# A change to a kernel

A Trainium2 kernel in raw Bass. Each change is traced through the code before it is run; then its result is given, and at the end why.

## The inputs

From the reference program:

~~~python
kernel_name = 'mk_macaron_d1_jaxref_r4_67c260'
~~~

The reference program's inputs, by name, type and shape:

~~~text
L0_attn_x: float32 [8, 1024, 256]
L0_attn_ln_g: float32 [256]
L0_attn_ln_b: float32 [256]
L0_attn_h1_w1: float32 [256, 1024]
L0_attn_h1_b1: float32 [1024]
L0_attn_h1_w2: float32 [1024, 256]
L0_attn_h1_b2: float32 [256]
L0_attn_h2_w1: float32 [256, 1024]
L0_attn_h2_b1: float32 [1024]
L0_attn_h2_w2: float32 [1024, 256]
L0_attn_h2_b2: float32 [256]
L0_attn_fm_w1: float32 [256, 1024]
L0_attn_fm_b1: float32 [1024]
L0_attn_fm_w2: float32 [1024, 256]
L0_attn_fm_b2: float32 [256]
L0_ffn_rms_w: float32 [256]
L0_ffn_gate_w: float32 [64, 256]
L0_ffn_w13: float32 [64, 256, 256]
L0_ffn_w2: float32 [64, 128, 256]
L0_ffn_sw_gate: float32 [256, 128]
L0_ffn_sw_up: float32 [256, 128]
L0_ffn_sw_down: float32 [128, 256]
~~~

## The kernel

This version passes the check below. Parts that the changes do not touch are left out, as marked.

~~~python
from contextlib import ExitStack
import concourse.bass as bass
import numpy as np
from concourse import mybir
fp32 = mybir.dt.float32
bf16 = mybir.dt.bfloat16
u32 = mybir.dt.uint32
ALU = mybir.AluOpType
ACT = mybir.ActivationFunctionType
AX = mybir.AxisListType
ds = bass.ds
P = 128
D = 256
KD = D // P
# ... lines 15 to 18 left out
GROUPS = TILES // GT
GW = GT * P
EXPERTS, INNER, CAP = 64, 128, 256
# ... lines 22 to 26 left out
        self.eng, self.sem, self.passed = eng, sem, passed
# ... lines 28 to 42 left out
    eng.wait_ge(sem, value)
    eng.sem_inc(passed, 1)
def keep_turning(pe, out, zeros, times):
    for _ in range(times):
        pe.matmul(out, zeros[:, 0:P], zeros[:, :], start=True, stop=True)
def rows(ap, g, tiles=GT):
    v = ap.rearrange("(g t p) n -> g p t n", t=tiles, p=P)
    return v[ds(g, 1), :, :, :].rearrange("a p t n -> p (a t) n")
class Semaphores:
    def __init__(self, nc, outer):
        self.nc, self.outer = nc, outer
        self.free, self.taken, self.spent, self.late, self.made = [], [], [], [], 0
    def take(self, gathers, late):
        if late:
            handle = self.spent.pop()
            self.late.append(handle)
            self.taken.append(handle)
            return handle
        if gathers:
            self.made += 1
            return self.outer.enter_context(self.nc.semaphore(f"gathers{self.made}"))
        if self.free:
            handle = self.free.pop()
        else:
            self.made += 1
            handle = self.outer.enter_context(self.nc.semaphore(f"signal{self.made}"))
        self.taken.append(handle)
        return handle
    def next_stage(self, pool):
        numbers = sorted(handle.num for handle in self.spent + self.late)
        while numbers:
            n = 1
            while n < len(numbers) and numbers[n] == numbers[0] + n:
                n += 1
            pool.sem_clear(range(numbers[0], numbers[0] + n))
            numbers = numbers[n:]
        self.free, self.spent, self.late = self.free + self.spent, [], []
    def end_stage(self):
        self.spent, self.taken = self.taken, []
    def keep(self):
        self.taken = []
class Kit:
    def __init__(self, nc, ctx, outer, tag):
        self.nc, self.ctx, self.outer, self.tag = nc, ctx, outer, tag
    def sb(self, name, shape, dt=fp32):
        return self.ctx.enter_context(self.nc.sbuf_tensor(f"{self.tag}_{name}", shape, dt))
    def ps(self, name, shape, dt=fp32):
        return self.ctx.enter_context(self.nc.psum_tensor(f"{self.tag}_{name}", shape, dt))
    def sem(self, name, gathers=False, late=False):
        return self.outer.take(gathers, late)
class Early:
    N, GATHERED = 4, 2
    def __init__(self, nc, kit, w):
        self.w, at = w, nc.sbuf_top - 5 * 4096
        def tiles(name, shape):
            nonlocal at
            out = []
            for s in range(self.N):
                out.append(nc.alloc_sbuf_tensor_at(f"early_{name}{s}", shape, fp32, offset=at))
                at += 4 * int(np.prod(shape[1:]))
            return out
        self.xg, self.w13, self.w2 = tiles("xg", [P, CH, D]), tiles("w13", [P, KD, 2 * INNER]), tiles("w2", [P, D])
        self.rows_loaded = [kit.sem(f"rows_loaded{s}", gathers=True) for s in range(self.N)]
        self.weights_loaded = kit.sem("weights_loaded")
    def load_weights(self, sp):
        for e in range(self.N):
            sp.dma_start(self.w13[e][:, :, :], self.w["w13"][e, :, :].rearrange("(p k) f -> p k f", k=KD)).then_inc(self.weights_loaded, 16)
            sp.dma_start(self.w2[e][:, :], self.w["w2"][e, :, :]).then_inc(self.weights_loaded, 16)
def dispatch(nc, outer, tag, consts, routing, x, w, xn_d, base_d, home, early):
    RX, RN, RB, F = 6, 4, 5, 2
    with ExitStack() as ctx:
        kit = Kit(nc, ctx, outer, tag)
        sb, ps, sem = kit.sb, kit.ps, kit.sem
        gate, rms_w = home.gate, home.rms_w
        sw_gate, sw_up = sb("sw_gate", [P, KD, INNER]), sb("sw_up", [P, KD, INNER])
        sw_down = sb("sw_down", [P, D])
        gate_rows = sb("gate_rows", [EXPERTS, D])
        x_in = [sb(f"x_in{s}", [P, GT, D]) for s in range(RX)]
# ... lines 121 to 126 stand in the diff
        mean_var = [sb(f"mean_var{s}", [P, GT, 2]) for s in range(F)]
        under, root = [[sb(f"{name}{s}", [P, 2, GT]) for s in range(F)] for name in ("under", "root")]
        c = [sb(f"c_{s}", [P, GT]) for s in range(F)]
        signed_mean, shift = [[sb(f"{name}{s}", [P, 2, GT]) for s in range(F)] for name in ("signed_mean", "shift")]
        top8 = [sb(f"top8_{s}", [P, GT, 8]) for s in range(F)]
        top8_at = [sb(f"top8_at{s}", [P, GT, 8], u32) for s in range(F)]
        chosen = [sb(f"chosen{s}", [P, 2, GT, EXPERTS], bf16) for s in range(F)]
        either = [sb(f"either{s}", [P, GT, EXPERTS], bf16) for s in range(F)]
        before = [sb(f"before{s}", [P, GT, EXPERTS], bf16) for s in range(F)]
        place_in = sb("place_in", [P, 2, GT, EXPERTS])
        at_place = [sb(f"at_place{s}", [P, 2, GT, CAP], bf16) for s in range(F)]
        token_of = [sb(f"token_of{s}", [P, 2, GT, 2, EXPERTS], bf16) for s in range(F)]
        expert_all, place_all = sb("expert_all", [P, 2, TILES]), sb("place_all", [P, 2, TILES])
        gap_all, late = sb("gap_all", [P, TILES]), sb("late", [P, 2, TILES])
        slot_f = sb("slot_f", [P, 2, TILES])
        list_parts = sb("list_parts", [P, CH, 2, EXPERTS])
        list_f = sb("list_f", [P, CH, EXPERTS])
        ps_t = [ps(f"ps_t{k}", [P, GW]) for k in range(KD)]
        ps_logits = ps_t[0][:, 0:GT * EXPERTS].rearrange("p (t e) -> p t e", t=GT)
        ps_place = ps("ps_place", [P, GT, EXPERTS])
        ps_gate, ps_up = ps("ps_gate", [P, GW]), ps("ps_up", [P, GW])
        ps_down = [ps(f"ps_down{k}", [P, 2, D]) for k in range(2)]
        ps_list = ps("ps_list", [P, CH, 2, EXPERTS])
        ps_list_flat = ps_list[:, :, :, :].rearrange("p c a e -> p (c a e)")
        rows_w, gate_turned, gate_ready = sem("rows_w"), sem("gate_turned"), sem("gate_ready")
        sw_loaded = sem("sw_loaded")
        x_loaded = [sem(f"x_loaded{s}") for s in range(RX)]
        xn_stored, base_stored = [sem(f"xn_stored{s}") for s in range(RN)], [sem(f"base_stored{s}") for s in range(RB)]
        bn_done, aggr_done, under_ready, rooted, signed, scales_ready = sem("bn_done"), sem("aggr_done"), sem("under_ready"), sem("rooted"), sem("signed"), sem("scales_ready")
        based, normed, weighed = sem("based"), sem("normed"), sem("weighed")
        turned, xn_t_ready = sem("turned"), sem("xn_t_ready")
        logits_ready, max_done, index_done = sem("logits_ready"), sem("max_done"), sem("index_done")
        gate_ready_up, silu_ready, hidden_ready = sem("gate_ready_up"), sem("silu_ready"), sem("hidden_ready")
        expert_done, chosen_done, either_ready = sem("expert_done"), sem("chosen_done"), sem("either_ready")
        counted, carried = sem("counted"), sem("carried")
        places_ready, place_in_done, place_ready = sem("places_ready"), sem("place_in_done"), sem("place_ready")
# ... lines 163 to 168 stand in the diff
        def _(sp):
            def load_x(g):
                if g >= RX:
                    sp.wait_ge(normed, g - RX + 1)
                sp.dma_start(x_in[g % RX][:, :, :], rows(x, g)).then_inc(x_loaded[g % RX], 16)
            def store_xn(g):
                sp.wait_ge(weighed, g + 1)
                sp.dma_start(rows(xn_d, g), xn[g % RN][:, :, :]).then_inc(xn_stored[g % RN], 16)
            def store_base(g):
                sp.wait_ge(half_added, g + 1)
                sp.wait_ge(base_ready, g + 1)
                sp.dma_start(rows(base_d, g), base[g % RB][:, :, :]).then_inc(base_stored[g % RB], 16)
            load_x(0)
            sp.dma_start(rms_w[:, :], w["rms_w"].partition_broadcast(P)).then_inc(rows_w, 16)
            sp.dma_start(gate_rows[:, :], w["gate_w"]).then_inc(rows_w, 16)
            load_x(1)
            sp.dma_start(sw_gate[:, :, :], w["sw_gate"].rearrange("(k p) n -> p k n", p=P)).then_inc(sw_loaded, 16)
            sp.dma_start(sw_up[:, :, :], w["sw_up"].rearrange("(k p) n -> p k n", p=P)).then_inc(sw_loaded, 16)
            sp.dma_start(sw_down[:, :], w["sw_down"]).then_inc(sw_loaded, 16)
            for g in range(2, RX):
                load_x(g)
            home.load(sp)
            for g in range(GROUPS):
                store_xn(g)
                if g + RX < GROUPS:
                    load_x(g + RX)
                if g >= 2:
                    store_base(g - 2)
                if g == GROUPS // 2:
                    early.load_weights(sp)
            store_base(GROUPS - 2)
            store_base(GROUPS - 1)
            for s in range(RN):
                sp.wait_ge(xn_stored[s], 16 * len(range(s, GROUPS, RN)))
            for s in range(RB):
                sp.wait_ge(base_stored[s], 16 * len(range(s, GROUPS, RB)))
        @block.gpsimd
        def _(pool):
            outer.next_stage(pool)
            def roots(g):
                pool.wait_ge(under_ready, 2 * (g + 1))
                if g >= F:
                    pool.wait_ge(normed, g - F + 1)
                mean = mean_var[g % F][:, :, 0].unsqueeze(1).broadcast_to([P, 2, GT])
                pool.tensor_tensor(signed_mean[g % F][:, :, :], mean, consts["signs"][:, :].rearrange("p (a t) -> p a t", a=2), ALU.mult).then_inc(signed, 1)
                pool.tensor_tensor(root[g % F][:, :, :], under[g % F][:, :, :], consts["minus_half"][:, :].rearrange("p (a t) -> p a t", a=2), ALU.pow).then_inc(rooted, 1)
            def scales(g):
                s = g % F
                pool.wait_ge(rooted, g + 1)
                pool.wait_ge(signed, g + 1)
                pool.tensor_scalar(c[s][:, :], root[s][:, 0, :], 0.5, 1.0, ALU.mult, ALU.add).then_inc(scales_ready, 1)
                pool.tensor_tensor(shift[s][:, :, :], signed_mean[s][:, :, :], root[s][:, :, :], ALU.mult).then_inc(scales_ready, 1)
            def weigh(g):
# ... lines 222 to 227 stand in the diff
                for t in range(1, GT):
                    if t > 1:
                        pool.wait_ge(counted, 3 * g + t - 1)
                    pool.tensor_tensor(now[:, t, :], now[:, t - 1, :], masks[:, t - 1, :], ALU.add).then_inc(counted, 1)
                pool.wait_ge(counted, 3 * g + 3)
                if g >= 1:
                    pool.wait_ge(places_ready, g)
                pool.tensor_tensor(before[(g + 1) % F][:, 0, :], now[:, GT - 1, :], masks[:, GT - 1, :], ALU.add).then_inc(carried, 1)
            pool.memset(before[0][:, 0, :], 0.0).then_inc(carried, 1)
            pool.wait_ge(rows_w, 16 * 2)
            roots(0)
            scales(0)
            roots(1)
            scales(1)
            weigh(0)
# ... lines 243 to 251 stand in the diff
                if g + 2 < GROUPS:
                    weigh(g + 2)
            for s in range(RN):
                pool.wait_ge(xn_stored[s], 16 * len(range(s, GROUPS, RN)))
            pool.wait_ge(finished, 3)
            for e in range(early.GATHERED):
                for part in range(CH):
                    pool.indirect_dma_start(
                        out=early.xg[e][:, part, :], out_offset=None, in_=xn_d,
                        in_offset=bass.IndirectOffsetOnAxis(ap=routing["lists"][:, e, part:part + 1], axis=0),
                    ).then_inc(early.rows_loaded[e], 16)
        @block.scalar
        def _(act):
            def normalise(g):
                s = g % F
                act.wait_ge(scales_ready, 2 * (g + 1))
                if g >= RB:
                    act.wait_ge(base_stored[g % RB], 16 * (g // RB))
                for t in range(GT):
                    act.activation(base[g % RB][:, t, :], x_in[g % RX][:, t, :], ACT.Identity, bias=shift[s][:, 0, t:t + 1], scale=c[s][:, t:t + 1]).then_inc(based, 1)
                if g >= RN:
                    act.wait_ge(xn_stored[g % RN], 16 * (g // RN))
                    act.wait_ge(turned, g - RN + 1)
                for t in range(GT):
                    last = act.activation(xn[g % RN][:, t, :], x_in[g % RX][:, t, :], ACT.Identity, bias=shift[s][:, 1, t:t + 1], scale=root[s][:, 1, t:t + 1])
                last.then_inc(normed, 1)
            def copy_turned(g):
# ... lines 279 to 287 stand in the diff
                    act.wait_ge(hidden_ready, g - F + 1)
                act.activation(silu[g % F][:, :], ps_gate[:, :], ACT.Silu).then_inc(silu_ready, 1)
            def tokens(g):
                s = g % F
                act.wait_ge(chosen_done, g + 1)
                if g >= F:
                    act.wait_ge(lists_added, g - F + 1)
                act.activation(token_of[s][:, :, :, 0, :], chosen[s][:, :, :, :], ACT.Copy, scale=consts["partition"][:, 0:1]).then_inc(token_ready, 1)
                for t in range(GT):
                    last = act.activation(token_of[s][:, :, t, 1, :], chosen[s][:, :, t, :], ACT.Copy, scale=float(g * GT + t))
                last.then_inc(token_ready, 1)
            normalise(0)
            act.wait_ge(gate_turned, 1)
# ... lines 301 to 306 stand in the diff
                if g + 1 < GROUPS:
                    copy_turned(g + 1)
                tokens(g)
                if g + 3 < GROUPS:
                    normalise(g + 3)
            act.wait_ge(gap_ready, GROUPS)
            act.activation(gap_all[:, :], gap_all[:, :], ACT.Exp).then_inc(exp_ready, 1)
        @block.vector
        def _(dve):
            def statistics(g):
                s = g % F
                dve.wait_ge(x_loaded[g % RX], 16 * (g // RX + 1))
                if g >= F:
                    dve.wait_ge(scales_ready, 2 * (g - F + 1))
                for t in range(GT):
                    dve.bn_stats(stats[s][:, t, :], x_in[g % RX][:, t, :]).then_inc(bn_done, 1)
                for t in range(GT):
                    dve.wait_ge(bn_done, GT * g + t + 1)
                    dve.bn_aggr(mean_var[s][:, t, :], stats[s][:, t, :]).then_inc(aggr_done, 1)
            def variances(g):
                s = g % F
                var = mean_var[s][:, :, 1]
                dve.wait_ge(aggr_done, GT * (g + 1))
                if g >= F:
                    dve.wait_ge(rooted, g - F + 1)
                dve.tensor_scalar(under[s][:, 0, :], var, LN_EPS, None, ALU.add).then_inc(under_ready, 1)
                dve.tensor_scalar(under[s][:, 1, :], var, 1.0 + RMS_EPS, LN_EPS * RMS_EPS, ALU.mult, ALU.add).then_inc(under_ready, 1)
            def choose(g):
                s, full, now = g % F, [P, 2, GT, EXPERTS], slice(g * GT, (g + 1) * GT)
                dve.wait_ge(logits_ready, g + 1)
                for t in range(GT):
                    dve.max(top8[s][:, t, :], ps_logits[:, t, :]).then_inc(max_done, 1)
                for t in range(GT):
                    dve.wait_ge(max_done, GT * g + t + 1)
                    dve.max_index(top8_at[s][:, t, :], top8[s][:, t, :], ps_logits[:, t, :]).then_inc(index_done, 1)
                dve.tensor_tensor(gap_all[:, now], top8[s][:, :, 1], top8[s][:, :, 0], ALU.subtract).then_inc(gap_ready, 1)
                dve.wait_ge(index_done, GT * (g + 1))
                dve.tensor_copy(expert_all[:, :, now], top8_at[s][:, :, 0:2].rearrange("p t k -> p k t")).then_inc(expert_done, 1)
                if g >= F:
                    dve.wait_ge(token_ready, 2 * (g - F + 1))
                    dve.wait_ge(place_in_done, g - F + 1)
                    dve.wait_ge(places_ready, g - F + 1)
                    dve.wait_ge(carried, g - F + 2)
                dve.wait_ge(expert_done, g + 1)
                dve.tensor_tensor(
                    chosen[s][:, :, :, :], iota_e[:, :].unsqueeze(1).unsqueeze(1).broadcast_to(full),
                    expert_all[:, :, now].unsqueeze(3).broadcast_to(full), ALU.is_equal).then_inc(chosen_done, 1)
                dve.wait_ge(chosen_done, g + 1)
                dve.tensor_tensor(either[s][:, :, :], chosen[s][:, 0, :, :], chosen[s][:, 1, :, :], ALU.add).then_inc(either_ready, 1)
            def places_at(g):
                dve.wait_ge(place_ready, g + 1)
                if g >= F:
                    dve.wait_ge(lists_added, g - F + 1)
                for k in range(2):
                    for t in range(GT):
                        last = dve.tensor_scalar(at_place[g % F][:, k, t, :], iota_c[:, :], place_all[:, k, g * GT + t:g * GT + t + 1], None, ALU.is_equal)
                last.then_inc(at_place_ready, 1)
            def shared_hidden(g):
                dve.wait_ge(silu_ready, g + 1)
                if g >= F:
                    dve.wait_ge(down_ready, g - F + 1)
                dve.tensor_tensor(hidden[g % F][:, :], silu[g % F][:, :], ps_up[:, :], ALU.mult).then_inc(hidden_ready, 1)
            def places(g):
                s, full = g % F, [P, 2, GT, EXPERTS]
                dve.wait_ge(places_ready, g + 1)
                dve.tensor_tensor(place_in[:, :, :, :], chosen[s][:, :, :, :], ps_place[:, :, :].unsqueeze(1).broadcast_to(full), ALU.mult).then_inc(place_in_done, 1)
                dve.wait_ge(place_in_done, g + 1)
                dve.tensor_reduce(place_all[:, :, g * GT:(g + 1) * GT], place_in[:, :, :, :], AX.X, ALU.add).then_inc(place_ready, 1)
            def add_shared(g):
                dve.wait_ge(based, GT * (g + 1))
                dve.wait_ge(down_ready, g + 1)
                rows_b = base[g % RB]
                dve.scalar_tensor_tensor(rows_b[:, 0:2, :], ps_down[0][:, :, :], 0.5, rows_b[:, 0:2, :], ALU.mult, ALU.add).then_inc(half_added, 1)
                dve.scalar_tensor_tensor(rows_b[:, 2:4, :], ps_down[1][:, :, :], 0.5, rows_b[:, 2:4, :], ALU.mult, ALU.add).then_inc(base_ready, 1)
            for g in range(2):
                statistics(g)
# ... lines 383 to 388 stand in the diff
                    statistics(g + 3)
                    variances(g + 3)
                if g:
                    places_at(g - 1)
                shared_hidden(g)
                if g == GROUPS - 1:
                    add_shared(g - 1)
                places(g)
                if 0 < g < GROUPS - 1:
                    add_shared(g - 1)
            places_at(GROUPS - 1)
            add_shared(GROUPS - 1)
            steps = 0
            def step(ins):
                nonlocal steps
                steps += 1
                ins.then_inc(finished, 1)
                dve.wait_ge(finished, steps)
            dve.wait_ge(lists_added, GROUPS + 1)
            step(dve.tensor_copy(list_parts[:, :, :, :], ps_list[:, :, :, :]))
            step(dve.scalar_tensor_tensor(list_f[:, :, :], list_parts[:, :, 1, :], float(P), list_parts[:, :, 0, :], ALU.mult, ALU.add))
            step(dve.tensor_copy(routing["lists"][:, :, :], list_f[:, :, :].rearrange("p c e -> p e c")))
            dve.wait_ge(place_ready, GROUPS)
            dve.wait_ge(expert_done, GROUPS)
            step(dve.tensor_scalar(late[:, :, :], place_all[:, :, :], float(CAP), float(2 * SLOTS), ALU.is_ge, ALU.mult))
            step(dve.scalar_tensor_tensor(slot_f[:, :, :], expert_all[:, :, :], float(CAP), place_all[:, :, :], ALU.mult, ALU.add))
            step(dve.tensor_tensor(slot_f[:, :, :], slot_f[:, :, :], late[:, :, :], ALU.add))
            step(dve.tensor_scalar(slot_f[:, :, :], slot_f[:, :, :], float(SLOTS), None, ALU.min))
            step(dve.tensor_copy(routing["slots"][:, :, :], slot_f[:, :, :].rearrange("p k t -> p t k")))
            dve.wait_ge(exp_ready, 1)
            step(dve.tensor_scalar(late[:, 0, :], gap_all[:, :], 1.0, None, ALU.add))
            step(dve.reciprocal(late[:, 0, :], late[:, 0, :]))
            step(dve.tensor_scalar(routing["halves"][:, :, 0], late[:, 0, :], 0.5, None, ALU.mult))
            step(dve.tensor_tensor(routing["halves"][:, :, 1], routing["halves"][:, :, 0], gap_all[:, :], ALU.mult))
        @block.tensor
        def _(pe):
            zeros = consts["zeros"]
            def turn(g):
                pe.wait_ge(weighed, g + 1)
                if g:
                    pe.wait_ge(index_done, GT * g)
                for k in range(KD):
                    for t in range(GT):
                        last = pe.transpose(ps_t[k][:, t * P:(t + 1) * P], xn[g % RN][:, t, k * P:(k + 1) * P], consts["eye"][:, :])
                last.then_inc(turned, 1)
            def router(g):
                pe.wait_ge(xn_t_ready, g + 1)
                for t in range(GT):
                    for k in range(KD):
                        last = pe.matmul(ps_logits[:, t, :], xn_t[g % F][:, k, t * P:(t + 1) * P], gate[:, k, :], start=(k == 0), stop=(k == KD - 1))
                last.then_inc(logits_ready, 1)
# ... lines 440 to 448 stand in the diff
                if g:
                    pe.wait_ge(half_added, g)
                    pe.wait_ge(base_ready, g)
                for t in range(GT):
                    last = pe.matmul(ps_down[t // 2][:, t % 2, :], hidden[g % F][:, t * P:(t + 1) * P], sw_down[:, :], start=True, stop=True)
                last.then_inc(down_ready, 1)
            def places(g):
                pe.wait_ge(either_ready, g + 1)
                pe.wait_ge(counted, 3 * (g + 1))
                if g:
                    pe.wait_ge(place_in_done, g)
                for t in range(GT):
                    pe.matmul(ps_place[:, t, :], consts["earlier"][:, :], either[g % F][:, t, :], start=True, stop=False)
                    last = pe.matmul(ps_place[:, t, :], consts["ones"][:, :], before[g % F][:, t, :], start=False, stop=True)
                last.then_inc(places_ready, 1)
            def lists(g):
                pe.wait_ge(at_place_ready, g + 1)
                pe.wait_ge(token_ready, 2 * (g + 1))
                for k in range(2):
                    for t in range(GT):
                        for c in range(CH):
                            last = pe.matmul(
                                ps_list[:, c, :, :], at_place[g % F][:, k, t, c::CH], token_of[g % F][:, k, t, :, :],
                                start=False, stop=False, skip_group_check=True)
                last.then_inc(lists_added, 1)
            pe.wait_ge(rows_w, 16 * 2)
            for k in range(KD):
                last = pe.transpose(ps_t[0][:, k * EXPERTS:(k + 1) * EXPERTS], gate_rows[:, k * P:(k + 1) * P], consts["eye"][0:EXPERTS, 0:EXPERTS])
            last.then_inc(gate_turned, 1)
            pe.matmul(ps_list_flat, zeros[:, 0:P], zeros[:, :], start=True, stop=False)
            pe.wait_ge(gate_ready, 1)
            turn(0)
            pe.wait_ge(sw_loaded, 16 * 3)
            for g in range(GROUPS):
                router(g)
                gate_up(g)
                if g + 1 < GROUPS:
                    turn(g + 1)
                if g:
                    down(g - 1)
                if g >= 2:
                    lists(g - 2)
                places(g)
            lists(GROUPS - 2)
            down(GROUPS - 1)
            lists(GROUPS - 1)
            pe.matmul(ps_list_flat, zeros[:, 0:P], zeros[:, :], start=False, stop=True).then_inc(lists_added, 1)
def experts(nc, outer, tag, consts, routing, w, xn_d, y_d, home, early):
    R, F, X = 4, 2, 3
    fr = mybir.dt.float32r
    with ExitStack() as ctx:
        kit = Kit(nc, ctx, outer, tag)
        sb, ps, sem = kit.sb, kit.ps, kit.sem
        w13, w2, xg = early.w13, early.w2, early.xg
        w13_hi, w13_lo = [[sb(f"w13_{part}{s}", [P, KD, 2 * INNER], fr) for s in range(F)] for part in ("hi", "lo")]
        x_hi, x_lo = [[sb(f"x_{part}{s}", [P, KD, CAP], fr) for s in range(X)] for part in ("hi", "lo")]
        silu = [sb(f"silu{s}", [P, CAP]) for s in range(F)]
        hidden = [sb(f"hidden{s}", [P, CAP]) for s in range(F)]
        y = [sb(f"y{s}", [P, CH, D]) for s in range(R)]
        zero_row = sb("zero_row", [1, D])
        ps_t = [ps(f"ps_t{s}", [P, KD, CAP]) for s in range(F)]
        ps_gu = [ps(f"ps_gu{s}", [P, 2, CAP]) for s in range(F)]
        ps_y = [ps(f"ps_y{s}", [P, CH, D]) for s in range(F)]
        w13_loaded = [sem(f"w13_loaded{s}") for s in range(R)]
        w2_loaded = [sem(f"w2_loaded{s}") for s in range(R)]
        rows_loaded, weights_loaded = early.rows_loaded, early.weights_loaded
        y_stored = [sem(f"y_stored{s}") for s in range(R)]
        routing["gathered"] = rows_loaded
        zero_filled, zero_stored = sem("zero_filled"), sem("zero_stored")
        turned, x_rounded, x_split = sem("turned"), sem("x_rounded"), sem("x_split")
        w_rounded, w_split = sem("w_rounded"), sem("w_split")
        gate_up_ready, silu_ready, hidden_ready = sem("gate_up_ready"), sem("silu_ready"), sem("hidden_ready")
        y_ready, y_copied = sem("y_ready"), sem("y_copied")
        block = ctx.enter_context(nc.Block())
        @block.sync
        def _(sp):
            def load_w13(e):
                if e >= R:
                    sp.wait_ge(w_split, e - R + 1)
# ... lines 528 to 561 left out
        def _(act):
            def round_weights(e):
# ... lines 564 to 569 left out
                act.activation(w13_hi[e % F][:, :, :], w13[e % R][:, :, :], ACT.Copy).then_inc(w_rounded, 1)
            def round_rows(e):
# ... lines 572 to 574 left out
                act.activation(x_hi[e % X][:, :, :], ps_t[e % F][:, :, :], ACT.Copy).then_inc(x_rounded, 1)
# ... lines 576 to 580 left out
            def copy_y(e):
# ... lines 582 to 584 left out
                act.activation(y[e % R][:, :, :], ps_y[e % F][:, :, :], ACT.Copy).then_inc(y_copied, 1)
# ... lines 586 to 607 left out
        def _(dve):
            def split_weights(e):
# ... lines 610 to 612 left out
                dve.tensor_tensor(w13_lo[e % F][:, :, :], w13[e % R][:, :, :], w13_hi[e % F][:, :, :].bitcast(fp32), ALU.subtract).then_inc(w_split, 1)
            def split_rows(e):
# ... lines 615 to 617 left out
                dve.tensor_tensor(x_lo[e % X][:, :, :], ps_t[e % F][:, :, :], x_hi[e % X][:, :, :].bitcast(fp32), ALU.subtract).then_inc(x_split, 1)
# ... lines 619 to 631 left out
            for e in range(EXPERTS):
# ... lines 633 to 638 left out
                if home and e % 8 == 7 and e // 8 < 6:
                    home.subtract(dve, e // 8)
        @block.tensor
        def _(pe):
            def turn(e):
# ... lines 644 to 646 left out
                for k in range(KD):
                    for c in range(CH):
                        last = pe.transpose(ps_t[e % F][:, k, c * P:(c + 1) * P], xg[e % R][:, c, k::KD], consts["eye"][:, :])
                last.then_inc(turned, 1)
            def gate_up(e):
# ... lines 652 to 655 left out
                terms = ((w13_hi, x_hi), (w13_lo, x_hi), (w13_hi, x_lo))
                for half in range(2):
                    n = 0
                    for k in range(KD):
                        for wt, xt in terms:
                            last = pe.matmul(ps_gu[e % F][:, half, :], wt[e % F][:, k, half * INNER:(half + 1) * INNER], xt[e % X][:, k, :], start=(n == 0), stop=(n == 2 * len(terms) - 1))
# ... lines 662 to 684 left out
class Home:
# ... lines 686 to 688 left out
        sb, sem = self.kit.sb, self.kit.sem
# ... lines 690 to 696 left out
    def load(self, sp):
# ... lines 698 to 702 left out
        for s, name in enumerate(("h1", "h2", "fm")):
            sp.dma_start(self.b1[:, s, :], w[name + "_b1"].rearrange("(c p) -> p c", p=P), allow_slow_non_contiguous=True).then_inc(self.b_loaded, 16)
        for s, name in enumerate(("h1", "h2")):
# ... lines 706 to 709 left out
    def make_weights(self):
        fr = mybir.dt.float32r
        self.weights_at = -(-self.kit.nc.sbuf_base // 32) * 32
        self.w1 = [[self.kit.sb(f"w1_{m}_{part}", [P, KD, 1024], fr) for part in "hl"] for m in range(3)]
        self.w2 = [[self.kit.sb(f"w2_{m}_{part}", [P, 1024 // P, D], fr) for part in "hl"] for m in range(3)]
    def part(self, n, p):
        return (self.w1, self.w2)[n % 2][n // 2][p][:, :, :].rearrange("p a b -> p (a b)")
    def round(self, act, n):
        act.wait_ge(self.loaded[n], 16)
        act.activation(self.part(n, 0), self.room[:, n, :], ACT.Copy).then_inc(self.rounded, 1)
    def subtract(self, dve, n):
        dve.wait_ge(self.rounded, n + 1)
        dve.tensor_tensor(self.part(n, 1), self.room[:, n, :], self.part(n, 0).bitcast(fp32), ALU.subtract).then_inc(self.split, 1)
def attention_to_end(nc, outer, tag, consts, routing, home, w, base_d, y_d, base1_d, xs_d, meta_d, y2_d, out):
    fr = mybir.dt.float32r
# ... lines 725 to 740 left out
        for bank in banks:
# ... lines 742 to 766 left out
    with ExitStack() as ctx:
        kit = Kit(nc, ctx, outer, tag)
        sb, ps, sem = kit.sb, kit.ps, kit.sem
# ... lines 770 to 772 left out
        n_t = [sb(f"n_t_{part}", [P, KD, GW], fr) for part in "hl"]
        m_t = [sb(f"m_t_{part}", [P, KD, GW], fr) for part in "hl"]
        gelu = [sb(f"gelu{s}", [P, GW]) for s in range(GELUS)]
        hid_pair = [sb(f"hid{s}", [P, 2, GW], fr) for s in range(PARTS)]
        hid = [[pair[:, part, :] for part in range(2)] for pair in hid_pair]
        over_hid = [nc.alloc_sbuf_tensor_at(f"final_total{11 + s}", [P, GT, D], fp32, offset=nc.sbuf_base - 2 * 4 * 2 * GW + s * 4 * 2 * GW) for s in range(2)]
# ... lines 779 to 796 left out
        xn_t = w2_rows[:, :, :].rearrange("p t d -> p (t d)").rearrange("p (k n) -> p k n", k=KD)
# ... lines 798 to 804 left out
        before, carry = sb("before", [P, GT - 1, EXPERTS], bf16), [sb(f"carry{s}", [P, EXPERTS], bf16) for s in range(2)]
# ... lines 806 to 808 left out
        ring = [ps(f"ring{s}", [P, GW]) for s in range(RING)]
        acc = [ps(f"acc{s}", [P, GW]) for s in range(3)]
        work = [ps(f"work{s}", [P, GW]) for s in range(2)]
# ... lines 812 to 815 left out
        WR, YR, OR, EF, EX = 8, 8, 8, 2, 3
# ... lines 817 to 825 left out
        ps_t = [ring[s][:, :].rearrange("p (k n) -> p k n", k=KD) for s in range(EF)]
# ... lines 827 to 835 left out
        sw_gate, sw_up, sw_down = over("sw_gate", [P, KD, INNER]), over("sw_up", [P, KD, INNER]), over("sw_down", [P, D])
# ... lines 837 to 845 left out
        xf_t = [over(f"xf_t{s}", [P, KD, GW]) for s in range(FF)]
        f_silu, f_hidden = [[over(f"{name}{s}", [P, GW]) for s in range(FF)] for name in ("silu", "hidden")]
# ... lines 848 to 891 left out
        sw_loaded, total_loaded = sem("sw_loaded"), [sem(f"total_loaded{s}") for s in range(10)]
# ... lines 893 to 923 left out
        def _(sp):
# ... lines 925 to 990 left out
            sp.dma_start(sw_gate[:, :, :], w["sw_gate"].rearrange("(k p) n -> p k n", p=P)).then_inc(sw_loaded, 16)
            sp.dma_start(sw_up[:, :, :], w["sw_up"].rearrange("(k p) n -> p k n", p=P)).then_inc(sw_loaded, 16)
            sp.dma_start(sw_down[:, :], w["sw_down"]).then_inc(sw_loaded, 16)
# ... lines 994 to 1037 left out
        def _(pool):
# ... lines 1039 to 1113 left out
            def mask(j):
                for c in range(2):
                    pool.wait_ge(scores_out, 2 * j + c + 1)
                    for lo in (0, CW):
                        tile = scores[:, c, lo:lo + P]
# ... lines 1119 to 1184 left out
        def _(act):
            act.activation(table_in[:, :], consts["partition"][:, :], ACT.Gelu)
            def turned_hi(j, what, dst, ready):
                for k in range(KD):
                    act.wait_ge(work_full[k], work_use(k, j, what) + 1)
                    act.activation(dst[0][:, k, :], work[k][:, :], ACT.Copy).then_inc(ready, 1)
# ... lines 1191 to 1214 left out
            def copy_turned(j):
                for k in range(KD):
                    act.wait_ge(work_full[k], work_use(k, j, TURN_X) + 1)
                    act.activation(xn_t[:, k, :], work[k][:, :], ACT.Copy).then_inc(x_turned, 1)
            def copy_scores(j):
                if j >= 2:
                    act.wait_ge(place_ready, j - 1)
                for c in range(2):
                    act.wait_ge(work_full[c], work_use(c, j, SCORES) + 1)
                    act.activation(scores[:, c, :], work[c][:, 0:CW + P], ACT.Copy).then_inc(scores_out, 1)
# ... lines 1225 to 1261 left out
            def f_copy_turned(g):
                if over_by(g):
                    act.wait_ge(f_gate_up_ready, over_by(g))
                for k in range(KD):
                    act.wait_ge(f_turned, g + 1)
                    act.activation(xf_t[slot(g)][:, k, :], f_turned_in(g)[k][:, :], ACT.Copy).then_inc(xf_t_ready, 1)
# ... lines 1268 to 1272 left out
            def weigh_shared(wt):
                for k in range(KD):
                    act.activation(wt[:, k, :], wt[:, k, :], ACT.Copy, scale=home.rms_column[:, k:k + 1]).then_inc(sw_weighed, 1)
            normalise(HALVES - 2)
            turned_hi(HALVES, TURN_M, m_t, m_hi)
            for c in range(FC):
# ... lines 1279 to 1281 left out
                if c == 2:
                    act.wait_ge(sw_loaded, 16 * 3)
                    weigh_shared(sw_gate)
                    weigh_shared(sw_up)
# ... lines 1286 to 1290 left out
            def round_weights(e):
# ... lines 1292 to 1294 left out
                act.activation(w13_hi[e % EF], e_w13[e % WR], ACT.Copy).then_inc(we_rounded, 1)
            def round_rows(e):
# ... lines 1297 to 1299 left out
                act.activation(x_hi[e % EX], ps_t[e % EF], ACT.Copy).then_inc(xe_rounded, 1)
# ... lines 1301 to 1305 left out
            def copy_y(e):
# ... lines 1307 to 1309 left out
                act.activation(y[e % OR], ps_y[e % EF], ACT.Copy).then_inc(y_copied, 1)
# ... lines 1311 to 1352 left out
            def weigh_rows(first, last):
                for g in range(first, last):
# ... lines 1355 to 1357 left out
                    for k in range(2):
                        act.activation(y_rows[g % FY][:, k, t, :], y_rows[g % FY][:, k, t, :], ACT.Copy, scale=halves[:, k, i:i + 1]).then_inc(odds_ready, 1)
# ... lines 1360 to 1378 left out
        def _(dve):
# ... lines 1380 to 1422 left out
            def choose(j):
# ... lines 1424 to 1431 left out
                dve.tensor_tensor(gap_all[:, h * GT:(h + 1) * GT], top8[:, :, 1], top8[:, :, 0], ALU.subtract).then_inc(gap_done, 1)
# ... lines 1433 to 1451 left out
            def slots(h):
# ... lines 1453 to 1458 left out
                dve.tensor_scalar(spare_half[:, :, :], lane[:, :, :], 0.5, (SLOTS + h * GW) / 2, ALU.mult, ALU.add).then_inc(slot_step, 1)
                dve.tensor_scalar(row_id[h % 2][:, :, :], lane[:, :, :], float(h * GW), None, ALU.add).then_inc(slot_step, 1)
# ... lines 1461 to 1480 left out
            def make_z(j):
# ... lines 1482 to 1484 left out
                for t in range(GT):
                    dve.tensor_scalar(z_of(j)[:, t, :], x1_of(j)[:, t, :], x_mv[:, t, 0:1], x_r1[:, t:t + 1], ALU.subtract, ALU.mult).then_inc(z_ready, 1)
            def n_first(j):
# ... lines 1488 to 1490 left out
                for t in range(GT):
                    dve.scalar_tensor_tensor(n_of(j)[:, t, :], x1_of(j)[:, t, :], x_mv[:, t, 0:1], g_row[:, :], ALU.subtract, ALU.mult).then_inc(n_ready, 1)
# ... lines 1493 to 1501 left out
            def residual_first(j):
                dve.wait_ge(u_scales, j + 1)
                for t in range(GT):
                    dve.scalar_tensor_tensor(t_rows[:, t, :], t_rows[:, t, :], u_mv[:, t, 0:1], g_row[:, :], ALU.subtract, ALU.mult).then_inc(t_step, 1)
# ... lines 1506 to 1513 left out
            def m_first(j):
                dve.wait_ge(p_scales, j + 1)
                for t in range(GT):
                    dve.scalar_tensor_tensor(t_rows[:, t, :], t_rows[:, t, :], p_mv[:, t, 0:1], g_row[:, :], ALU.subtract, ALU.mult).then_inc(t_step, 1)
# ... lines 1518 to 1521 left out
            def turned_lo(j, what, dst, hi_count, hi_sem, ready):
                for k in range(KD):
                    dve.wait_ge(hi_sem, hi_count + k + 1)
                    dve.tensor_tensor(dst[1][:, k, :], work[k][:, :], dst[0][:, k, :].bitcast(fp32), ALU.subtract).then_inc(ready, 1)
            def rest(j, pos):
# ... lines 1527 to 1530 left out
                dve.tensor_tensor(hid[n % PARTS][1][:, :], gelu[n % GELUS][:, :], hid[n % PARTS][0][:, :].bitcast(fp32), ALU.subtract).then_inc(hid_ready, 1)
# ... lines 1532 to 1639 left out
            def first_centred(t):
                dve.wait_ge(x_stats, 2 * t + 2)
                dve.scalar_tensor_tensor(n_of(0)[:, t, :], x1_of(0)[:, t, :], x_mv[:, t, 0:1], g_row[:, :], ALU.subtract, ALU.mult).then_inc(n_ready, 1)
# ... lines 1643 to 1669 left out
            def scale_rows(first, last, steps, scaled):
# ... lines 1671 to 1679 left out
                dve.tensor_tensor(f_shift[:, now], b, f_work[:, now], ALU.subtract).then_inc(f_scaled, 1)
# ... lines 1681 to 1704 left out
            def f_add_rows(g, part, rows_first):
                xs, ys, tiles = total_of(g), y_rows[g % FY], (2 * part, 2 * part + 1) if part == 0 or g == GROUPS - 1 else (2 * part,)
# ... lines 1707 to 1709 left out
                else:
                    dve.wait_ge(f_shared, 2 * g + part + 1)
# ... lines 1712 to 1731 left out
            def split_weights(e):
# ... lines 1733 to 1735 left out
                dve.tensor_tensor(w13_lo[e % EF], e_w13[e % WR], w13_hi[e % EF].bitcast(fp32), ALU.subtract).then_inc(we_split, 1)
            def split_rows(e):
# ... lines 1738 to 1740 left out
                dve.tensor_tensor(x_lo[e % EX], ps_t[e % EF], x_hi[e % EX].bitcast(fp32), ALU.subtract).then_inc(xe_split, 1)
# ... lines 1742 to 1799 left out
        def _(pe):
# ... lines 1801 to 1822 left out
            def down(j, pos, m=None):
# ... lines 1824 to 1827 left out
                if m == FM:
                    for t in range(GT):
# ... lines 1830 to 1832 left out
                        for q, (wp, xp) in enumerate(TERMS):
# ... lines 1834 to 1837 left out
                else:
                    for k in range(KD):
# ... lines 1840 to 1842 left out
                        for q, (wp, xp) in enumerate(TERMS):
# ... lines 1844 to 1857 left out
            def router(j):
                pe.wait_ge(x_turned, KD * (j - 1))
                for t in range(GT):
                    for k in range(KD):
                        last = pe.matmul(work[0][:, t * EXPERTS:(t + 1) * EXPERTS], xn_t[:, k, t * P:(t + 1) * P], gate[:, k, :], start=(k == 0), stop=(k == KD - 1))
# ... lines 1863 to 1872 left out
            def score_tiles(j):
                pe.wait_ge(acc_free, bank_use(j, H2, 1) + 1)
                for c in range(2):
# ... lines 1876 to 1881 left out
                    for lo, width, s in ((0, CW, 2 * c), (CW, P, 2 * c + 1)):
                        for k in range(KD):
                            last = pe.matmul(work[c][:, lo:lo + width], proj[:, 1, k, s * P:(s + 1) * P], proj[:, 0, k, 2 * (c + 1) * P - width:2 * (c + 1) * P], start=(k == 0), stop=(k == KD - 1))
# ... lines 1885 to 1999 left out
            def f_gate_up(g):
# ... lines 2001 to 2003 left out
                for wt, dst in ((sw_gate, f_gate[slot(g)]), (sw_up, f_up[slot(g)])):
                    for k in range(KD):
                        last = pe.matmul(dst[:, :], wt[:, k, :], xf_t[slot(g)][:, k, :], start=(k == 0), stop=(k == KD - 1))
# ... lines 2007 to 2017 left out
            pe.wait_ge(sw_loaded, 16 * 3)
# ... lines 2019 to 2034 left out
            def turn_slots(e):
# ... lines 2036 to 2038 left out
                for k in range(KD):
                    for c in range(CH):
                        last = pe.transpose(ps_t[e % EF][:, k, c * P:(c + 1) * P], xg[e % YR][:, c, k::KD], consts["eye"][:, :])
                last.then_inc(slots_turned, 1)
            def gate_up(e):
# ... lines 2044 to 2047 left out
                terms = ((w13_hi, x_hi), (w13_lo, x_hi), (w13_hi, x_lo))
                for half in range(2):
                    n = 0
                    for k in range(KD):
                        for wt, xt in terms:
                            last = pe.matmul(ps_gu[e % EF][:, half, :], wt[e % EF][:, k, half * INNER:(half + 1) * INNER], xt[e % EX][:, k, :], start=(n == 0), stop=(n == 2 * len(terms) - 1))
# ... lines 2054 to 2096 left out
    sb = kit.sb
# ... lines 2098 to 2154 left out
_FFN = ["rms_w", "gate_w", "w13", "w2", "sw_gate", "sw_up", "sw_down"]
# ... lines 2156 to 2173 left out
~~~

## The check

Each version is built for the chip and then run in the instruction-level simulator with its race detector on. The run must end, and the outputs must be finite and agree with the reference within bounds. A version can fail by a data race, a semaphore race, a deadlock, NaN or inf, wrong values, a read of memory that it has not written, or a refusal by the build. The simulator fills memory that was never written with NaN and refuses most reads of bytes that still belong to an earlier tile.

## Change 1, to the kernel above

~~~diff
--- before.py
+++ after.py
@@ -121,6 +121,9 @@
         xn = [sb(f"xn{s}", [P, GT, D]) for s in range(RN)]
         base = [sb(f"base{s}", [P, GT, D]) for s in range(RB)]
         xn_t = [sb(f"xn_t{s}", [P, KD, GW]) for s in range(F)]
+        fr = mybir.dt.float32r
+        t_hi, t_lo = [[sb(f"t_{part}{s}", [P, KD, GW], fr) for s in range(F)] for part in ("hi", "lo")]
+        sw_hi, sw_lo = [[sb(f"sw_{part}{s}", [P, KD, INNER], fr) for s in range(2)] for part in ("hi", "lo")]
         silu = [sb(f"silu{s}", [P, GW]) for s in range(F)]
         hidden = [sb(f"hidden{s}", [P, GW]) for s in range(F)]
         stats = [sb(f"stats{s}", [P, GT, 6]) for s in range(F)]
@@ -163,6 +166,7 @@
         at_place_ready, token_ready, lists_added = sem("at_place_ready"), sem("token_ready"), sem("lists_added")
         down_ready, half_added, base_ready = sem("down_ready"), sem("half_added"), sem("base_ready")
         exp_ready, gap_ready, finished = sem("exp_ready"), sem("gap_ready"), sem("finished")
+        t_rounded, t_split, sw_rounded, sw_split = sem("t_rounded"), sem("t_split"), sem("sw_rounded"), sem("sw_split")
         iota_e, iota_c = consts["iota_e"], consts["iota_c"]
         block = ctx.enter_context(nc.Block())
         @block.sync
@@ -222,6 +226,11 @@
                 pool.wait_ge(normed, g + 1)
                 rows_n = xn[g % RN][:, :, :]
                 pool.tensor_tensor(rows_n, rows_n, rms_w[:, :].unsqueeze(1).broadcast_to([P, GT, D]), ALU.mult).then_inc(weighed, 1)
+            def split_turned(g):
+                pool.wait_ge(t_rounded, g + 1)
+                if g >= F:
+                    pool.wait_ge(gate_ready_up, g - F + 1)
+                pool.tensor_tensor(t_lo[g % F][:, :, :], xn_t[g % F][:, :, :], t_hi[g % F][:, :, :].bitcast(fp32), ALU.subtract).then_inc(t_split, 1)
             def counts(g):
                 now, masks = before[g % F], either[g % F]
                 pool.wait_ge(either_ready, g + 1)
@@ -243,9 +252,12 @@
             roots(2)
             scales(2)
             weigh(1)
+            split_turned(0)
             for g in range(GROUPS):
                 pool.wait_ge(carried, g + 1)
                 counts(g)
+                if g + 1 < GROUPS:
+                    split_turned(g + 1)
                 if g + 3 < GROUPS:
                     roots(g + 3)
                     scales(g + 3)
@@ -279,9 +291,13 @@
                 act.wait_ge(turned, g + 1)
                 if g >= F:
                     act.wait_ge(gate_ready_up, g - F + 1)
+                    act.wait_ge(t_split, g - F + 1)
                 for k in range(KD):
                     last = act.activation(xn_t[g % F][:, k, :], ps_t[k][:, :], ACT.Copy)
                 last.then_inc(xn_t_ready, 1)
+                for k in range(KD):
+                    last = act.activation(t_hi[g % F][:, k, :], ps_t[k][:, :], ACT.Copy)
+                last.then_inc(t_rounded, 1)
             def silu_of(g):
                 act.wait_ge(gate_ready_up, g + 1)
                 if g >= F:
@@ -301,6 +317,9 @@
             act.activation(gate[:, :, :], ps_t[0][:, 0:KD * EXPERTS].rearrange("p (k e) -> p k e", k=KD), ACT.Copy).then_inc(gate_ready, 1)
             normalise(1)
             copy_turned(0)
+            act.wait_ge(sw_loaded, 16 * 3)
+            for a, wt in enumerate((sw_gate, sw_up)):
+                act.activation(sw_hi[a][:, :, :], wt[:, :, :], ACT.Copy).then_inc(sw_rounded, 1)
             normalise(2)
             for g in range(GROUPS):
                 silu_of(g)
@@ -383,6 +402,9 @@
                 variances(g)
             statistics(2)
             variances(2)
+            for a, wt in enumerate((sw_gate, sw_up)):
+                dve.wait_ge(sw_rounded, a + 1)
+                dve.tensor_tensor(sw_lo[a][:, :, :], wt[:, :, :], sw_hi[a][:, :, :].bitcast(fp32), ALU.subtract).then_inc(sw_split, 1)
             for g in range(GROUPS):
                 choose(g)
                 if g + 3 < GROUPS:
@@ -440,9 +462,13 @@
             def gate_up(g):
                 if g:
                     pe.wait_ge(hidden_ready, g)
-                for wt, out in ((sw_gate, ps_gate), (sw_up, ps_up)):
-                    for k in range(KD):
-                        last = pe.matmul(out[:, :], wt[:, k, :], xn_t[g % F][:, k, :], start=(k == 0), stop=(k == KD - 1))
+                pe.wait_ge(sw_split, 2)
+                pe.wait_ge(t_split, g + 1)
+                for a, out in enumerate((ps_gate, ps_up)):
+                    terms = ((sw_hi[a], t_hi), (sw_lo[a], t_hi), (sw_hi[a], t_lo))
+                    for n in range(KD * len(terms)):
+                        k, (wt, xt) = n % KD, terms[n // KD]
+                        last = pe.matmul(out[:, :], wt[:, k, :], xt[g % F][:, k, :], start=(n == 0), stop=(n == KD * len(terms) - 1))
                 last.then_inc(gate_ready_up, 1)
             def down(g):
                 pe.wait_ge(hidden_ready, g + 1)
~~~

### Trace

1. The hunks in order.
 - Hunk 1 adds SBUF `t_hi`, `t_lo` (2 slots each, [P, KD, GW] float32r) and `sw_hi`, `sw_lo` (2 each, [P, KD, INNER] float32r).
 - Hunk 2 takes semaphores `t_rounded`, `t_split`, `sw_rounded`, `sw_split`.
 - Hunk 3 adds the Pool function `split_turned(g)`: `xn_t - t_hi` into `t_lo`.
 - Hunk 4 calls it before the loop for 0, and after `counts(g)` for g+1.
 - Hunk 5 adds to ACT `copy_turned` a wait on `t_split` and a second pair of reads of `ps_t[k]` into `t_hi`, counted by `t_rounded`.
 - Hunk 6 adds ACT rounding of `sw_gate`, `sw_up`.
 - Hunk 7 adds DVE subtraction into `sw_lo`.
 - Hunk 8 makes PE `gate_up` six matmuls per bank from the split operands, behind `sw_split` and `t_split`.

2. Space. The slices `[:, 2:4, :]` of `ps_down` and the one-bank `ps_t` [P, GW] give GT = 4, GW = 512. Added: 4 × 2·512·4 = 16384 bytes, and 4 × 2·128·4 = 4096 bytes, 20480 in all per partition. The large printed tiles of the stage come to about 100 KiB before the change, and `early` takes 20480. The size of `home` and the constants stand in lines left out, so the total cannot be formed. Nothing printed shows an overflow.

3. Operands. Does Pool touch PSUM? `split_turned` reads `xn_t` and `t_hi` and writes `t_lo`, all from `sb`, so the rule that GpSimd has no PSUM access is kept. The matmuls pair float32r with float32r, [128,128] against [128,512], into one 2 KiB bank. Each new tile has a writer before its reader: `t_hi` by ACT, `t_lo` by Pool, `sw_hi` by ACT after `act.wait_ge(sw_loaded, 16 * 3)`, `sw_lo` by DVE after `sw_rounded`. Whether Pool rounds a float32r output well is not something the Trainium skill says; that stays open but no printed line faults it.

4. Accumulation in `gate_up`. For n = 0..5, k = 0,1,0,1,0,1 and the terms are 0,0,1,1,2,2. `start` holds at n = 0 only, `stop` at n = 5. Each bank gets one group of six, gate first and then up, in different banks. The sum is hi·hi + lo·hi + hi·lo, as in `experts`. Correct.

5. Slot reuse. Could `copy_turned(2)` overwrite slot 0 while it is read? `t_hi[0]` is read by PE `gate_up(0)` (wait `gate_ready_up` 1) and Pool `split_turned(0)` (wait `t_split` 1). `xn_t[0]` is read by `router(0)`, ahead of `gate_up(0)` on PE, where matmuls complete in program order, and by Pool, under the same `t_split` wait. `t_lo[0]` is rewritten by `split_turned(2)` behind `gate_ready_up` ≥ 1. These close for every g.

6. Deadlock at the start. DVE stops at `dve.wait_ge(sw_rounded, a + 1)` after `variances(2)`. ACT reaches that rounding after `normalise(0)`, `normalise(1)` and `copy_turned(0)`. `copy_turned(0)` needs `turned` 1, which needs `weighed` 1, from Pool `weigh(0)`, which stands after `scales(1)` and needs from DVE only statistics and variances 0 and 1, already issued by DVE. No need runs back to DVE's `choose(0)`, since `turn(0)` has no `index_done` wait. Pool's `split_turned(0)` needs `t_rounded` 1, from that same `copy_turned(0)`. It passes.

7. Deadlock in the loop, at g = 3. Pool after `counts(3)` waits `t_rounded` 5, from `copy_turned(4)`, which ACT issues after `silu_of(3)`. That needs `gate_ready_up` 4; `gate_up(3)` needs `t_split` 4, given in Pool's trip 2. `turn(4)` needs `weighed` 5, from `weigh(4)` in Pool's trip 2, and `index_done` 16 from `choose(3)`. `counts(3)` needs `either_ready` 4 from the same `choose(3)`. No cycle. At the last trip `if g + 1 < GROUPS` drops the call, and the total of `t_split` is GROUPS, as `gate_up` needs.

8. The PSUM source of the new reads. `ps_t[0]` is more than a transpose target: `ps_logits = ps_t[0][:, 0:GT * EXPERTS]`, its first 256 columns, is the router's output. In `copy_turned` ACT issues, in order: copy of `ps_t[0]` into `xn_t`; copy of `ps_t[1]` into `xn_t` with `last.then_inc(xn_t_ready, 1)`; then the new `act.activation(t_hi[g % F][:, k, :], ps_t[k][:, :], ACT.Copy)` for k = 0 and 1 with `t_rounded`.
 Who waits for those last two before writing `ps_t[0]`? `router(g)` opens with `pe.wait_ge(xn_t_ready, g + 1)` and has no other wait. Its matmuls write `ps_logits[:, t, :]` with `start=(k == 0)`.

9. Run at g = 0. PE has done `turn(0)` and waited on `sw_loaded` 48. `xn_t_ready` becomes 1 when the second `xn_t` copy ends. From then on PE may write columns 0..255 of `ps_t[0]`, while ACT is still to read all 512 columns of `ps_t[0]` into `t_hi[0][:, 0, :]`. Could a later wait order them? `t_split` stands in `gate_up`, after `router` on PE, so it comes too late. Does `sw_loaded` help? It counts DMAs of the shared weights, not ACT. Nothing puts the `t_hi` read before the router's write, nor the write before the read. At g = 1 and the last g the waits are the same shape.

10. The consequence. This is an unordered read and write of the same bytes, and of one bank by two engines; the Trainium skill's PSUM page says that TensorE writing and ScalarE reading the same bank and quadrant at once is a collision with no arbitration. If the write wins, `t_hi` holds logits. The old kernel had no read of `ps_t` after `xn_t_ready`, so its router wait was enough.

11. The remaining writer of `ps_t`. `turn(g + 1)` follows `gate_up(g)` on PE, which waited `t_split` g+1; Pool raised that only after `t_rounded` g+1, after both `t_hi` copies. So the next transpose is ordered, and the second bank `ps_t[1]` has no unordered writer.

12. `gate` is copied from `ps_t[0]` before `turn(0)` behind `gate_ready`, unchanged. The `sw_hi` rounding has a single count to 2 and `sw_split` likewise; each new semaphore is incremented by one engine only. No semaphore race shows.

13. Weighing. Steps 8 and 9 show a missing order on every trip, first at g = 0, independent of timing as a dependency; a detector of unordered accesses should meet it before any final comparison. Wrong values would be its effect, ranked behind. The open space total and the Pool float32r output are lesser doubts. The forecast is a data race in `ps_t[0]` between ACT's `t_hi` copy and the router's matmuls.

Verdict before the run: it fails with a data race (chance of passing: 4 in 100).

### Result

The version failed with a data race.

~~~text
PsumBankConflict: PSUM bank conflict (core 0): PE WRITE(dispatch0_ps_t0) and the earlier Activation READ(dispatch0_ps_t0) both use PSUM bank 0, partitions 0-31, and nothing orders them: the earlier instruction is Activation instruction #20 and engine PE is only synchronized with Activation instructions through #19.
Prior Instruction I-647 : ACT Activation out=[dt.float32r@dispatch0_t_hi0_set:[[1024, 128], [1, 512]]] in=[dt.float32@dispatch0_ps_t0_set:[[512, 128], [1, 512]], 0, 1, 0] func=ActivationFunctionType.Copy 
Current Instruction I-2118 :  PE Matmult wait:S[signal46]>=1 out=[dt.float32@dispatch0_ps_t0_set:[[512, 128], [1, 64]]] in=[dt.float32@home_gate_set:[[128, 128], [1, 64]], dt.float32@dispatch0_xn_t0_set:[[1024, 128], [1, 128]]] start_tensor_calc=True stop_tensor_calc=False tile_size=(128, 128) tile_position=(0, 0) 
~~~

## Trying a fix

Steps 8 and 9 found this fault. Activation #20, I-647, is the `t_hi` read of `ps_t[0]`; PE's I-2118 is the first `router` matmul at g = 0, synchronized only through #19, the last `xn_t` copy. `router` must wait for `t_rounded`; keeping both reads in PSUM preserves the split.

~~~diff
--- before.py
+++ after.py
@@ -456,4 +456,5 @@
             def router(g):
                 pe.wait_ge(xn_t_ready, g + 1)
+                pe.wait_ge(t_rounded, g + 1)
                 for t in range(GT):
                     for k in range(KD):
~~~

`t_rounded` reaches g + 1 only after both `t_hi` copies, so the router's write follows every ACT read of `ps_t`. ACT needs nothing from `router(g)` to finish `copy_turned(g)`, so no cycle arises; the next increment needs `turn(g + 1)`, which stands after this wait. No space is added. A fault hidden behind the first remains possible, chiefly Pool's float32r output or the values, but the printed waits around the new tiles close. Chance of passing: 87 in 100.

The patched version passed the check.

The run confirms that the patched version builds and passes; it was not run on a chip. The patch cures the fault: the `t_hi` reads now come before the router's writes. It orders slightly more than the fault needs, because `router(g)` writes only `ps_t[0]`, yet `t_rounded` also makes it wait for the read of `ps_t[1]`. The older wait on `xn_t_ready` is now implied. No printed line shows a second place to mend.

## Why change 1 failed

The deciding rule is that two engines on one PSUM bank and quadrant must be ordered, as the Trainium skill's PSUM page states. Before the change, no read of `ps_t` followed the increment of `xn_t_ready` within `copy_turned(g)`, so the router's single wait covered the reads of its trip.

That page says the hardware does not arbitrate and raises an error, and that colliding readers mostly get wrong data. On a chip that would apply if the two overlap; that is not run.

The trace in hindsight. Two details are false. Step 2 gives the slice `[:, 2:4, :]` to `ps_down`, but in `add_shared` it is taken of `rows_b`, a tile of `base`, while `ps_down[k]` has the shape [P, 2, D]. GT = 4 still holds, and nothing later rests on the slip. Step 10 says that the old kernel had no read of `ps_t` after `xn_t_ready`. That holds for ACT's reads in `copy_turned(g)`, but DVE's `choose(g)` reads `ps_t[0]` later, through `ps_logits`. Those reads wait for `logits_ready`, and `turn(g + 1)` waits for `index_done`, so they are ordered and the forecast stands. Steps 8 and 9 decided the case.

Step 2 left the space total open because of lines left out, and step 3 left open how Pool rounds a float32r output. The patched version keeps all those tiles and the Pool subtraction, so both doubts close for the build and the simulator only. The trace named no second fault, and the run showed none.

To carry over. When a change adds another read of a PSUM bank, check whether it falls after the increment that lets the bank's next writer start. Include writers that reach the bank through another view, as `ps_logits` does in `ps_t[0]`.
